# Rebalancing start-up loads and engine work, and reordering the hand-over from the shared expert to the routed experts

A Trainium2 kernel in raw Bass, reviewed for correctness before it was run.

## The reference

~~~python
import numpy as np
import jax
import jax.numpy as jnp
def _softmax(x, axis=-1):
    return jax.nn.softmax(x, axis=axis)
def _gelu(x):
    return jax.nn.gelu(x, approximate=True)
def _silu(x):
    return jax.nn.silu(x)
def _sigmoid(x):
    return jax.nn.sigmoid(x)
def _layernorm(x, axis=-1, eps=1e-05):
    m = jnp.mean(x, axis=axis, keepdims=True)
    v = jnp.var(x, axis=axis, keepdims=True)
    return (x - m) / jnp.sqrt(v + eps)
def _scatter_add(tgt, idx, src, axis=0):
    return tgt.at[idx].add(src)
def _segment_sum(src, seg, n):
    return jax.ops.segment_sum(src, seg, n)
kernel_name = 'mk_adaln_ffn_d2_seqx_r8_3db213'
def setup_inputs(seed: int=0):
    np.random.seed(seed)
    _w = jnp.asarray
    def _rec_inputs():
        import jax
        import jax.numpy as jnp
        _rk = jax.random.key(seed)
        x = -0.000125 + 0.9999 * jax.random.normal(jax.random.fold_in(_rk, 1), (128, 32, 256), jnp.float32)
        _lenS = 32 - jax.random.randint(jax.random.fold_in(_rk, 7), (128,), 0, max(1, 32 // 4) + 1, jnp.int32)
        _lenS2 = 32 - jax.random.randint(jax.random.fold_in(_rk, 8), (128,), 0, max(1, 32 // 4) + 1, jnp.int32)
        itok_B_0_7 = jax.random.randint(jax.random.fold_in(_rk, 11), (128,), 0, 8, jnp.int32)
        fside_8xS_0 = -0.00162727 + 0.0609077 * jax.random.normal(jax.random.fold_in(_rk, 12), (8, 32), jnp.float32)
        itok_B_0_6 = jax.random.randint(jax.random.fold_in(_rk, 13), (128,), 0, 7, jnp.int32)
        return (x, itok_B_0_7, fside_8xS_0, itok_B_0_6)
    x, itok_B_0_7, fside_8xS_0, itok_B_0_6 = _rec_inputs()
    def _L0_cond_setup():
        import jax, jax.numpy as jnp
        import numpy as np
        B, C, T = (64, 32, 256)
        D, N = (32, 8)
        key = jax.random.key(seed)
        k_x, k_s, k_w, k_b = jax.random.split(key, 4)
        scale = 1.0 / np.sqrt(C)
        x = jax.random.normal(k_x, (B, C, T), dtype=jnp.float32)
        subjects = jax.random.randint(k_s, (B,), 0, N, dtype=jnp.int64)
        weights = jax.random.normal(k_w, (N, C, D), dtype=jnp.float32) * scale
        bias = jax.random.normal(k_b, (N, D), dtype=jnp.float32) * scale
        return {'x': x, 'subjects': subjects, 'weights': weights, 'bias': bias}
    _L0_cond_all = _L0_cond_setup()
    _L0_cond_in = {k: v for k, v in _L0_cond_all.items() if k in ('weights',)}
    del _L0_cond_all
    def _L0_ffn_setup():
        import jax, jax.numpy as jnp
        import numpy as np
        TOP_K = 2
        ROUTE_SCALE = 1.0
        key = jax.random.key(seed)
        ks = jax.random.split(key, 8)
        B, S, D = (4, 256, 256)
        E, I = (8, 176)
        SI = 2 * I
        s = lambda d: 1.0 / np.sqrt(d)
        return {'x': jax.random.normal(ks[0], (B, S, D), jnp.float32), 'gate_w': jax.random.normal(ks[1], (E, D), jnp.float32) * s(D), 'w1': jax.random.normal(ks[2], (E, I, D), jnp.float32) * s(D), 'w2': jax.random.normal(ks[3], (E, D, I), jnp.float32) * s(I), 'w3': jax.random.normal(ks[4], (E, I, D), jnp.float32) * s(D), 'sw1': jax.random.normal(ks[5], (SI, D), jnp.float32) * s(D), 'sw2': jax.random.normal(ks[6], (D, SI), jnp.float32) * s(SI), 'sw3': jax.random.normal(ks[7], (SI, D), jnp.float32) * s(D)}
    _L0_ffn_all = _L0_ffn_setup()
    _L0_ffn_in = {k: v for k, v in _L0_ffn_all.items() if k in ('gate_w', 'w1', 'w2', 'w3', 'sw1', 'sw2', 'sw3')}
    del _L0_ffn_all
    def _L1_cond_setup():
        import jax, jax.numpy as jnp
        import numpy as np
        B, T, D_IN, D_OUT = (16, 256, 256, 256)
        N_ADAPTERS, RANK = (8, 16)
        key = jax.random.key(seed)
        k_x, k_w, k_a, k_b, k_s, k_idx = jax.random.split(key, 6)
        x = jax.random.normal(k_x, (B, T, D_IN), dtype=jnp.float32)
        W = jax.random.normal(k_w, (D_OUT, D_IN), dtype=jnp.float32) * (1.0 / np.sqrt(D_IN))
        A = jax.random.normal(k_a, (N_ADAPTERS, RANK, D_IN), dtype=jnp.float32) * 0.02
        Bm = jax.random.normal(k_b, (N_ADAPTERS, D_OUT, RANK), dtype=jnp.float32) * 0.02
        scalings = jnp.ones((N_ADAPTERS,), dtype=jnp.float32)
        adapter_idx = jax.random.randint(k_idx, (B,), 0, N_ADAPTERS, dtype=jnp.int32)
        return {'x': x, 'W': W, 'A': A, 'Bm': Bm, 'scalings': scalings, 'adapter_idx': adapter_idx}
    _L1_cond_all = _L1_cond_setup()
    _L1_cond_in = {k: v for k, v in _L1_cond_all.items() if k in ('W', 'A', 'Bm', 'scalings')}
    del _L1_cond_all
    def _L1_ffn_setup():
        import jax, jax.numpy as jnp
        import numpy as np
        BF16 = jnp.bfloat16
        E4M3 = jnp.float8_e4m3fn
        FEATURES = 256
        HIDDEN = 1024
        B, S = (4, 256)
        def _qdot(x, w, out_dtype=BF16):
            return jnp.dot(x.astype(E4M3), w.astype(E4M3), preferred_element_type=out_dtype)
        key = jax.random.key(seed)
        k1, k2, k3 = jax.random.split(key, 3)
        x = jax.random.normal(k1, (B, S, FEATURES), dtype=BF16)
        w_gating = jax.random.normal(k2, (2, FEATURES, HIDDEN), dtype=jnp.float32) / np.sqrt(FEATURES)
        w_linear = jax.random.normal(k3, (HIDDEN, FEATURES), dtype=jnp.float32) / np.sqrt(HIDDEN)
        return {'x': x, 'w_gating': w_gating, 'w_linear': w_linear}
    _L1_ffn_all = _L1_ffn_setup()
    _L1_ffn_in = {k: v for k, v in _L1_ffn_all.items() if k in ('w_gating', 'w_linear')}
    del _L1_ffn_all
    return {'x': x, 'itok_B_0_7': itok_B_0_7, 'fside_8xS_0': fside_8xS_0, 'itok_B_0_6': itok_B_0_6, 'L0_cond_weights': _L0_cond_in['weights'], 'L0_ffn_gate_w': _L0_ffn_in['gate_w'], 'L0_ffn_w1': _L0_ffn_in['w1'], 'L0_ffn_w2': _L0_ffn_in['w2'], 'L0_ffn_w3': _L0_ffn_in['w3'], 'L0_ffn_sw1': _L0_ffn_in['sw1'], 'L0_ffn_sw2': _L0_ffn_in['sw2'], 'L0_ffn_sw3': _L0_ffn_in['sw3'], 'L1_cond_W': _L1_cond_in['W'], 'L1_cond_A': _L1_cond_in['A'], 'L1_cond_Bm': _L1_cond_in['Bm'], 'L1_cond_scalings': _L1_cond_in['scalings'], 'L1_ffn_w_gating': _L1_ffn_in['w_gating'], 'L1_ffn_w_linear': _L1_ffn_in['w_linear']}
def reference(x, itok_B_0_7, fside_8xS_0, itok_B_0_6, L0_cond_weights, L0_ffn_gate_w, L0_ffn_w1, L0_ffn_w2, L0_ffn_w3, L0_ffn_sw1, L0_ffn_sw2, L0_ffn_sw3, L1_cond_W, L1_cond_A, L1_cond_Bm, L1_cond_scalings, L1_ffn_w_gating, L1_ffn_w_linear):
    import jax
    import jax.numpy as jnp
    def _L0_cond_ref(x, subjects, weights, bias):
        import jax, jax.numpy as jnp
        import numpy as np
        B, C, T = (64, 32, 256)
        D, N = (32, 8)
        w = weights[subjects]
        b = bias[subjects]
        out = jnp.einsum('bct,bcd->bdt', x, w)
        out = out + b[:, :, None]
        return out
    def _L0_ffn_ref(x, gate_w, w1, w2, w3, sw1, sw2, sw3):
        import jax, jax.numpy as jnp
        import numpy as np
        TOP_K = 2
        ROUTE_SCALE = 1.0
        B, S, D = x.shape
        E = gate_w.shape[0]
        xt = x.reshape(-1, D)
        T = xt.shape[0]
        scores = jax.nn.softmax((xt @ gate_w.T).astype(jnp.float32), axis=-1)
        top_w, top_idx = jax.lax.top_k(scores, TOP_K)
        top_w = (top_w * ROUTE_SCALE).astype(x.dtype)
        dense_w = jnp.zeros((T, E), x.dtype).at[jnp.arange(T)[:, None], top_idx].add(top_w)
        y = jnp.zeros_like(xt)
        for e in range(E):
            h = jax.nn.silu(xt @ w1[e].T) * (xt @ w3[e].T)
            y = y + dense_w[:, e:e + 1] * (h @ w2[e].T)
        z = jax.nn.silu(xt @ sw1.T) * (xt @ sw3.T) @ sw2.T
        return (y + z).reshape(B, S, D)
    def _L1_cond_ref(x, W, A, Bm, scalings, adapter_idx):
        import jax, jax.numpy as jnp
        import numpy as np
        B, T, D_IN, D_OUT = (16, 256, 256, 256)
        N_ADAPTERS, RANK = (8, 16)
        H = jnp.einsum('btd,od->bto', x, W)
        A_b = A[adapter_idx]
        B_b = Bm[adapter_idx]
        s_b = scalings[adapter_idx]
        xa = jnp.einsum('btd,brd->btr', x, A_b)
        delta = jnp.einsum('btr,bor->bto', xa, B_b)
        delta = jax.lax.stop_gradient(delta * s_b[:, None, None])
        return H + delta
    def _L1_ffn_ref(x, w_gating, w_linear):
        import jax, jax.numpy as jnp
        import numpy as np
        BF16 = jnp.bfloat16
        E4M3 = jnp.float8_e4m3fn
        FEATURES = 256
        HIDDEN = 1024
        B, S = (4, 256)
        def _qdot(x, w, out_dtype=BF16):
            return jnp.dot(x.astype(E4M3), w.astype(E4M3), preferred_element_type=out_dtype)
        ff_gate = _qdot(x, w_gating[0])
        gate_value = jax.nn.gelu(ff_gate)
        ff1 = _qdot(x, w_gating[1])
        activations = gate_value * ff1
        outputs = _qdot(activations, w_linear)
        return outputs
    x = x + _L0_ffn_ref(_L0_cond_ref(x, itok_B_0_7, L0_cond_weights, fside_8xS_0), L0_ffn_gate_w, L0_ffn_w1, L0_ffn_w2, L0_ffn_w3, L0_ffn_sw1, L0_ffn_sw2, L0_ffn_sw3)
    x = x + _L1_ffn_ref(_L1_cond_ref(x, L1_cond_W, L1_cond_A, L1_cond_Bm, L1_cond_scalings, itok_B_0_6), L1_ffn_w_gating, L1_ffn_w_linear)
    return x
_drawn_inputs = setup_inputs
def setup_inputs(seed=0):
    import zlib
    import numpy as np
    out = dict(_drawn_inputs(seed))
    spreads = {'L1_cond_scalings': (1.0, 0.2)}
    factors = {}
    for name, (base, spread) in spreads.items():
        noise = np.random.default_rng([zlib.crc32(name.encode()), seed]).standard_normal(out[name].shape)
        drawn = base * np.exp(spread * noise) if base else spread * noise
        out[name] = jnp.asarray(drawn.astype(out[name].dtype))
    for name, factor in factors.items():
        out[name] = (out[name] * factor).astype(out[name].dtype)
    return out
~~~

## The kernel before

This version passed the check below.

Parts that the change does not touch are left out, as marked.

~~~python
from contextlib import ExitStack
import numpy as np
import concourse.bass as bass
from concourse import mybir
F32 = mybir.dt.float32
F32R = mybir.dt.float32r
BF16 = mybir.dt.bfloat16
F16 = mybir.dt.float16
F8 = mybir.dt.float8e4
I32 = mybir.dt.int32
ALU = mybir.AluOpType
ACT = mybir.ActivationFunctionType
AX = mybir.AxisListType
P = 128
BATCH, CH, D = 128, 32, 256
TOK = BATCH * CH
TILES = TOK // P
GT = 4
GTOK = GT * P
GROUPS = TILES // GT
BPT = P // CH
E, INNER = 8, 176
SHARED = 2 * INNER
REST = INNER - P
LO_AT = 64
COLS = 32
HALF = GROUPS // 2
SC = 118
SCH = [(0, SC), (SC, SC), (2 * SC, SHARED - 2 * SC)]
KC = D // P
HID = 1024
HC = HID // P
SLOT_TILES = 2 * TILES + E
PAIRS = SLOT_TILES // 2
USED_TILES = 2 * TILES + E - 1
WORDS = SLOT_TILES // 8
W_STEPS = PAIRS // 2 - 2
WG_COLS = KC * 2 * HID // W_STEPS
WL_COLS = HC * D // W_STEPS
L1_PARTS = 4
WARM = 22
EARLY = GROUPS - 2
ENTRIES = 2 * TILES
FIRST_LANES = 36
POOL_PLACES = 28
MASKED = -1e30
C_ID, C_LOW, C_BLK, _, C_ADAPTER, _, C_DESC, C_EXCL, C_J = 0, 128, 256, 260, 261, 262, 264, 272, 336
C_PACK = C_J + P
C_TOKEN = C_PACK + SLOT_TILES
C_COLS = C_TOKEN + TILES
MIDDLE = TOK // 2
FP8_MAX = 240.0
LAST = ((0, 2, 6), (2, 3, 7), (3, 4, 5))
def tiles_of(i):
    return min(2, USED_TILES - 2 * i)
def adaln_ffn(nc, front_in, pick_in, adapters, consts, table, x, gate, sw13, sw2, rw13, rw2, l1w, scal, wgate, wlin, out, kept, slots_out):
# ... lines 57 to 61 left out
    with ctx:
# ... lines 63 to 69 left out
        def sem(name):
            return ctx.enter_context(nc.semaphore(name))
        def psum(name, shape, dt=F32):
            return ctx.enter_context(nc.psum_tensor(name, shape, dt))
# ... lines 74 to 219 left out
        S = {}
        def s(name):
            if name not in S:
                S[name] = sem(name)
            return S[name]
        for name in ("ids_in front_in pick_in table_in const_in shapes_in gate_in sw_in hot_ready rows_ready c_link c_prep out_ready bias_made bias_ready "
                     "cond_done xt_ready T_done xtT_ready gate_spread raw_done raw_kept logit_psum "
                     "m_sub m_exp r_ob r_rank r_digits r_lanes r_places r_listed r_perm r_expert sw_hi sw_split "
                     "r_equal r_scaled xs_hi xs_split g_done u_done sil_ready h_ready hh_ready hs_split z_done z_added "
                     "rw_hi rw_split "
                     "xr_T xr_hi xr_split up_done silr_ready hr_ready hr_T hr_hi hr_split y_done y_kept "
# ... lines 231 to 243 left out
        yg_in = [sem(f"yg_in{k}") for k in range(2)]
        o_out = [sem(f"o_out{k}") for k in range(2)]
        ident = cst[:, C_ID:C_ID + P]
        def picks(t0, t1):
            shape = [P, t1 - t0, CH, E]
            return (tabr[:, :, :].unsqueeze(1).broadcast_to(shape),
                    hot[:, t0:t1, :].unsqueeze(2).broadcast_to(shape))
        block = ctx.enter_context(nc.Block())
        @block.sync
        def _(sp):
            sp.dma_start(tabr[:, :, :].rearrange("p j e -> p (j e)"), table).then_inc(s("table_in"), 16)
            sp.dma_start(xres[:, 0:2, :], x_t[0][:, 0:2, :]).then_inc(x_first[0], 16)
            def load_x(g):
                sp.dma_start(xres[:, g * GT:(g + 1) * GT, :], x_t[g]).then_inc(x_in[g], 16)
            def load_expert(e):
                for raw, src in ((w13raw, rw13), (w2raw, rw2)):
                    sp.dma_start(raw[:, e, :], src[:, e, :]).then_inc(rw_in[e], 16)
            def keep(g):
                sp.wait_ge(s("xt_ready"), g * GT + GT)
                sp.dma_start(kept_t[g], xtr_of(g)).then_inc(kept_early if g < GROUPS - 2 else kept_late, 16)
            for g in range(1, 5):
                load_x(g)
            sp.dma_start(swst[:, :], sw13).then_inc(s("sw_in"), 16)
            sp.dma_start(sw2st[:, :], sw2).then_inc(s("sw_in"), 16)
            for g in range(5, GROUPS):
                load_x(g)
            for g in range(GROUPS - 2):
                keep(g)
            for g in range(GROUPS - 2, GROUPS):
                load_expert(g - GROUPS + 2)
                keep(g)
            load_expert(2)
            load_expert(3)
            for e in range(4, E):
                sp.wait_ge(s("u_done"), e - 3)
                load_expert(e)
            sp.wait_ge(s("r_perm"), 1)
            sp.wait_ge(s("u_done"), EARLY * 3)
            sp.wait_ge(s("xs_split"), EARLY + 1)
            sp.dma_start(l1st[:, :, :], l1w).then_inc(s("l1_in"), 16)
            def load_step(p):
                if p >= 2:
                    sp.wait_ge(s("w_cast"), p - 1)
                for st, src, cols in ((wgst, wgate, WG_COLS), (wlst, wlin, WL_COLS)):
                    sp.dma_start(st[:, p * cols:(p + 1) * cols], src[:, p * cols:(p + 1) * cols]).then_inc(st_in[p % 2], 16)
            for i in range(PAIRS):
                if i % 2 == 0 and i // 2 < W_STEPS:
                    load_step(i // 2)
                sp.wait_ge(s("y_kept"), i + 1)
                n = tiles_of(i)
                sp.dma_start(slots_out_t[:, 2 * i:2 * i + n, :], yr[:, i % 2].rearrange("p (j f) -> p j f", j=2)[:, 0:n]).then_inc(y_out[i % 2], 16)
            for k in range(2):
                sp.wait_ge(y_out[k], 16 * PAIRS // 2)
            sp.sem_inc(s("y_stored"), 1)
            for g in range(GROUPS - 1):
                sp.wait_ge(s("fin_ready"), g * 2 + 2)
                sp.dma_start(out_t[g], fin[:, g % 2]).then_inc(o_out[g % 2], 16)
            for n, (j0, j1, _) in enumerate(LAST):
                sp.wait_ge(s("last_ready"), n + 1)
                sp.dma_start(out_t[GROUPS - 1][:, j0:j1, :], fin[:, 1, j0:j1, :]).then_inc(o_out[1], 16)
            sp.wait_ge(o_out[0], 16 * GROUPS // 2)
            sp.wait_ge(o_out[1], 16 * (GROUPS // 2 - 1 + len(LAST)))
        @block.gpsimd
        def _(pool):
            pool.memset(onesb[:, :], 1.0).then_inc(s("c_prep"), 1)
            pool.memset(segm[:, :, :], 1.0).then_inc(s("c_prep"), 1)
            pool.wait_ge(s("c_prep"), 2)
            pool.memset(segm[:, :, 0:1], 0.0).then_inc(s("c_prep"), 1)
            pool.memset(gate4[:, :, :, :], 0.0).then_inc(s("gate_spread"), 1)
            pool.wait_ge(s("gate_in"), 32)
            pool.wait_ge(s("gate_spread"), 1)
            for m in range(HALF):
                pool.tensor_copy(gate4[:, :, m, m * E:(m + 1) * E], gatew[:, :, :]).then_inc(s("gate_spread"), 1)
            pool.wait_ge(s("sw_in"), 32)
            for k in range(KC):
                pool.tensor_copy(sw13h[:, k, :], swst[:, k * 2 * SHARED:(k + 1) * 2 * SHARED]).then_inc(s("sw_hi"), 1)
            def shared_x_hi(i):
                pool.wait_ge(s("xtT_ready"), i * 2 + 2)
                pool.tensor_copy(x_hi_of(i).rearrange("p a b -> p (a b)"), xT_of(i)[:, :, :].rearrange("p a b -> p (a b)")
                                 ).then_inc(s("xs_hi"), 1)
            shared_x_hi(0)
            pool.tensor_copy(sw2h[:, :, :].rearrange("p a b -> p (a b)"), sw2st[0:SC, :]).then_inc(s("sw_hi"), 1)
            shared_x_hi(1)
            pool.wait_ge(s("r_digits"), 1)
            for c in range(POOL_PLACES):
                t = c % TILES
                if c % 28 == 0:
                    pool.wait_ge(s("u_done"), (c // 28 + 1) * 3)
                pool.tensor_scalar(places[:, c, :], cst[:, C_J:C_J + SLOT_TILES], placef[:, c:c + 1],
                                   cst[:, C_TOKEN + t:C_TOKEN + t + 1], ALU.is_equal, ALU.mult).then_inc(s("r_places"), 1)
            pool.wait_ge(s("r_perm"), 1)
            pool.wait_ge(kept_early, 16 * (GROUPS - 2))
# ... lines 336 to 354 left out
            def final(g):
                for h in range(2):
                    pool.wait_ge(s("ob_ready"), g * 2 + h + 1)
                    if h == 0 and g >= 2:
                        pool.wait_ge(o_out[g % 2], 16 * (g // 2))
                    pool.tensor_tensor(fin[:, g % 2, 2 * h:2 * h + 2, :].rearrange("p a b -> p (a b)"),
# ... lines 361 to 373 left out
            pool.wait_ge(s("xm_T"), 1)
            gather_tile(1, 3)
            for g in range(GROUPS):
                if g >= 1:
                    final(g - 1)
                if g + 2 < GROUPS:
                    gather(g + 2)
        @block.scalar
        def _(act):
            act.dma_start(front[:, :], front_in).then_inc(s("front_in"), 16)
            act.dma_start(pick[:, :], pick_in).then_inc(s("pick_in"), 16)
            act.dma_start(xres[:, 2:GT, :], x_t[0][:, 2:GT, :]).then_inc(x_first[1], 16)
            act.dma_start(cst[:, 0:C_BLK], consts[:, 0:C_BLK]).then_inc(s("shapes_in"), 16)
            act.dma_start(gatew[:, :, :], gate).then_inc(s("gate_in"), 16)
            act.dma_start(cst[:, C_BLK:C_COLS], consts[:, C_BLK:C_COLS]).then_inc(s("const_in"), 16)
            act.dma_start(scl[:, :], scal).then_inc(s("gate_in"), 16)
            act.dma_start(idi[:, :], adapters.partition_broadcast(P)).then_inc(s("ids_in"), 16)
            def conditioned(i):
                if i == 0:
                    act.wait_ge(s("bias_ready"), 1)
                for b in range(BPT):
                    act.wait_ge(s("cond_done"), i * BPT + b + 1)
                    act.activation(xtr_of(i)[:, b, :], bank[b][:, 0:D], ACT.Identity,
                                   bias=bias[:, i * GT + b:i * GT + b + 1]).then_inc(s("xt_ready"), 1)
            def shared_x_hi(i):
                act.wait_ge(s("xtT_ready"), i * 2 + 2)
                act.wait_ge(s("xs_hi"), i)
                if i >= 2:
                    act.wait_ge(s("u_done"), (i - 1 if i <= EARLY else i) * 3)
# ... lines 403 to 422 left out
            def shared_silu(i, c, buffers=hidden_s):
                sil, b, rows = buffers[0], c % 2, SCH[c][1]
                act.wait_ge(s("g_done"), i * 3 + c + 1)
                if c >= 2:
                    act.wait_ge(s("h_ready"), i * 3 + c - 1)
                act.activation(sil[0:rows, b, :], bank[b][0:rows, :], ACT.Silu).then_inc(s("sil_ready"), 1)
            def shared_h_hi(i, c, buffers=hidden_s, first=False):
                _, hsf, hsh, _ = buffers
                b, rows = c % 2, SCH[c][1]
                act.wait_ge(s("h_ready"), i * 3 + c + 1)
                if c == 0 and not first:
                    act.wait_ge(s("z_done"), i * 2)
                act.activation(hsh[0:rows, c, :], hsf[0:rows, b, :], ACT.Copy).then_inc(s("hh_ready"), 1)
            def shared_act(i, buffers=hidden_s, chunks=range(3), between=()):
                for c in chunks:
                    shared_silu(i, c, buffers)
                    shared_h_hi(i, c, buffers)
                    if between:
                        token_places(*between[c])
            def routed_weight_hi(i):
                act.wait_ge(rw_in[i], 32)
                act.activation(w13h[:, i, :], w13raw[:, i, :], ACT.Copy)
                act.activation(w2h[:, i, :], w2raw[:, i, :], ACT.Copy).then_inc(s("rw_hi"), 1)
            act.wait_ge(s("sw_split"), KC)
            act.wait_ge(s("xt_ready"), TILES)
            act.wait_ge(s("bias_ready"), 2)
            routed_weight_hi(0)
            act.wait_ge(kept_early, 16 * (GROUPS - 2))
            shared_silu(0, 0)
            keep_raw(1)
            routed_weight_hi(1)
# ... lines 454 to 463 left out
            act.wait_ge(kept_late, 16 * 2)
            def token_places(c0, c1):
                for c in range(c0, c1):
                    t = c % TILES
                    act.wait_ge(s("r_equal"), c - POOL_PLACES + 1)
                    act.activation(places[:, c, :], places[:, c, :], ACT.Copy, scale=cst[:, C_TOKEN + t:C_TOKEN + t + 1]
                                   ).then_inc(s("r_scaled"), 1)
            shared_act(1)
# ... lines 472 to 576 left out
        def _(dve):
# ... lines 578 to 583 left out
            def one_hot_rows(t0, t1):
                shape = [P, t1 - t0, E]
                dve.tensor_tensor(hot[:, t0:t1, :], front[:, t0:t1].unsqueeze(2).broadcast_to(shape),
                                  front[:, TILES:].bitcast(F32).unsqueeze(1).broadcast_to(shape), ALU.is_equal
                                  ).then_inc(s("hot_ready"), 1)
            one_hot_rows(0, GT)
            selected = [0]
            def weigh_rows(t0, t1):
                link(dve.tensor_tensor(prod[:, 0:t1 - t0], *picks(t0, t1), ALU.mult))
            def add_rows(t0, t1):
                dve.tensor_reduce(wrow[:, t0:t1, :].rearrange("p t j -> p (t j)"),
# ... lines 595 to 597 left out
                dve.wait_ge(s("rows_ready"), selected[0])
            def shared_x_lo(i):
                dve.wait_ge(s("xs_hi"), i + 1)
                if i == EARLY:
                    dve.wait_ge(s("u_done"), EARLY * 3)
                elif i <= 1:
                    dve.wait_ge(s("raw_done"), 1)
                dve.tensor_tensor(x_lo_of(i).rearrange("p a b -> p (a b)"), xT_of(i)[:, :, :].rearrange("p a b -> p (a b)"),
                                  x_hi_of(i).bitcast(F32).rearrange("p a b -> p (a b)"), ALU.subtract).then_inc(s("xs_split"), 1)
            dve.wait_ge(s("table_in"), 16)
            dve.wait_ge(s("hot_ready"), 1)
            weigh_rows(0, GT)
            dve.wait_ge(s("pick_in"), 16)
            dve.tensor_scalar(hot_out[:, :], pick[:, 0:BATCH], pick[:, BATCH + CH:BATCH + CH + 1].bitcast(F32),
                              pick[:, BATCH + CH + 1:].bitcast(F32), ALU.is_equal, ALU.mult).then_inc(s("out_ready"), 1)
            add_rows(0, GT)
            one_hot_rows(GT, TILES)
            dve.wait_ge(s("hot_ready"), 2)
            def shared_weight_lo(k):
                dve.wait_ge(s("sw_hi"), k + 1)
                if k < KC:
                    dve.tensor_tensor(sw13l[:, k, :], swst[:, k * 2 * SHARED:(k + 1) * 2 * SHARED],
                                      sw13h[:, k, :].bitcast(F32), ALU.subtract).then_inc(s("sw_split"), 1)
                else:
                    dve.tensor_tensor(sw2l[:, :, :].rearrange("p a b -> p (a b)"), sw2st[0:SC, :],
                                      sw2h[:, :, :].bitcast(F32).rearrange("p a b -> p (a b)"), ALU.subtract
                                      ).then_inc(s("sw_split"), 1)
# ... lines 625 to 630 left out
            shared_weight_lo(2)
            dve.wait_ge(s("shapes_in"), 16)
            dve.wait_ge(s("const_in"), 16)
            dve.tensor_scalar(lowb[:, :], cst[:, C_LOW:C_LOW + P], -1.0, None, ALU.add)
            dve.tensor_copy(seq[:, :], cst[:, C_J:C_J + P])
            dve.wait_ge(s("gate_in"), 32)
            dve.wait_ge(s("ids_in"), 16)
            dve.tensor_scalar(amask[:, :], idi[:, :], cst[:, C_ADAPTER:C_ADAPTER + 1], scl[:, 0:1],
                              ALU.is_equal, ALU.mult)
            def shared_mul(i, chunks=range(3), buffers=hidden_s):
                for c in chunks:
                    hidden_mul(i, c, buffers)
                    hidden_lo(i, c, buffers)
            def hidden_mul(i, c, buffers=hidden_s):
# ... lines 645 to 650 left out
                dve.tensor_tensor(hsf[0:rows, b, :], sil[0:rows, b, :], bank[2 + b][0:rows, :],
                                  ALU.mult).then_inc(s("h_ready"), 1)
            def hidden_lo(i, c, buffers=hidden_s):
                _, hsf, hsh, hsl = buffers
                rows, b = SCH[c][1], c % 2
                dve.wait_ge(s("hh_ready"), i * 3 + c + 1)
                dve.tensor_tensor(hsl[0:rows, c, :], hsf[0:rows, b, :], hsh[0:rows, c, :].bitcast(F32),
                                  ALU.subtract).then_inc(s("hs_split"), 1)
            def add_shared(i, halves=range(2)):
                for h in halves:
                    dve.wait_ge(s("z_done"), i * 2 + h + 1)
# ... lines 662 to 705 left out
            dve.tensor_tensor_scan(upto[:, :, :].rearrange("p e t -> p (e t)"), segm[:, :, :].rearrange("p e t -> p (e t)"),
                                   ohb[:, :, :].rearrange("p e t -> p (e t)"), 0.0, ALU.mult, ALU.add).then_inc(s("r_ob"), 1)
            shared_x_lo(2)
            hidden_mul(1, 0)
# ... lines 710 to 764 left out
            link(dve.tensor_scalar(te3[:, :], te2[:, :], float(E - 1), None, ALU.min))
            link(dve.tensor_tensor(te2[:, :], te3[:, :], cst[0:1, C_PACK:C_PACK + SLOT_TILES], ALU.mult))
            link(dve.tensor_reduce(words[:, :], te2[:, :].rearrange("p (q m) -> p q m", m=8), AX.X, ALU.add))
            dve.tensor_copy(tword[:, :], words[:, :]).then_inc(s("r_expert"), 1)
# ... lines 769 to 771 left out
            hidden_mul(3, 0)
            add_shared(2, [0])
            hidden_lo(3, 0)
            add_shared(2, [1])
            dve.wait_ge(s("u_done"), 9)
            one_hot_places(28, 40)
# ... lines 778 to 786 left out
            hidden_mul(4, 0)
            add_shared(3, [0])
            hidden_lo(4, 0)
            add_shared(3, [1])
            dve.wait_ge(s("u_done"), 12)
            one_hot_lanes(FIRST_LANES, FIRST_LANES + 9)
            hidden_mul(4, 1)
            shared_x_lo(5)
            hidden_lo(4, 1)
            one_hot_lanes(FIRST_LANES + 9, FIRST_LANES + 18)
            hidden_mul(4, 2)
            one_hot_lanes(FIRST_LANES + 18, ENTRIES)
            hidden_lo(4, 2)
            routed_weight_lo(2)
            hidden_mul(5, 0)
            add_shared(4, [0])
            hidden_lo(5, 0)
            add_shared(4, [1])
            dve.wait_ge(s("r_listed"), 1)
            dve.tensor_scalar(perm[:, :], bank[5][:, 0:SLOT_TILES], float(MIDDLE), None, ALU.add).then_inc(s("r_perm"), 1)
            routed_weight_lo(3)
            routed_weight_lo(4)
            hidden_mul(5, 1)
            routed_weight_lo(5)
            hidden_lo(5, 1)
            hidden_mul(5, 2)
            routed_weight_lo(6)
            hidden_lo(5, 2)
            routed_weight_lo(7)
            def routed_x_lo(i, k):
                dve.wait_ge(s("xr_hi"), i + 1)
                n = tiles_of(i) * KC * P
                dve.tensor_tensor(xgl[:, k, 0:n], bank[3 - k][:, 0:n], xgh[:, k, 0:n].bitcast(F32),
                                  ALU.subtract).then_inc(s("xr_split"), 1)
            def routed_mul(i):
                for j in range(tiles_of(i)):
                    dve.wait_ge(s("silr_ready"), 2 * i + j + 1)
                    dve.tensor_tensor(hr[:, j, :], silr[:, j, 0:P], bank[j][:, INNER:INNER + P], ALU.mult)
                    dve.tensor_tensor(hr[:, 2, j * LO_AT:j * LO_AT + REST], silr[:, j, P:INNER], bank[j][:, INNER + P:2 * INNER],
                                      ALU.mult).then_inc(s("hr_ready"), 1)
            def routed_h_lo(i):
                dve.wait_ge(s("hr_hi"), 2 * i + 1)
                n = tiles_of(i)
                dve.tensor_tensor(hrl[:, 0:n, :], bank[4][:, 0:n * P].rearrange("p (a b) -> p a b", a=n),
                                  hrh[:, 0:n, 0, :].bitcast(F32), ALU.subtract).then_inc(s("hr_split"), 1)
                dve.wait_ge(s("hr_hi"), 2 * i + 2)
                spare = slice(LO_AT, LO_AT + REST)
                for j, own, other in ((0, slice(0, REST), spare), (1, spare, slice(0, REST)))[0:n]:
                    ins = dve.tensor_tensor(hrh[other, j, 1, :], bank[7][own, 0:P], hrh[own, j, 1, :].bitcast(F32), ALU.subtract)
                ins.then_inc(s("hr_split"), 1)
            dve.wait_ge(s("hs_split"), EARLY * 3)
            routed_x_lo(0, 0)
            routed_x_lo(1, 1)
            add_shared(EARLY - 1)
            link(dve.tensor_scalar(hr[:, 2, :], ident[:, 0:P], 0.0, None, ALU.mult))
            routed_mul(0)
            shared_x_lo(EARLY)
            def cast_step(p):
                dve.wait_ge(st_in[p % 2], 32 * (p // 2 + 1))
                at_g, at_l = p * WG_COLS, p * WL_COLS
                dve.tensor_scalar(wg8[:, :, :, :].rearrange("p a b c -> p (a b c)")[:, at_g:at_g + WG_COLS],
                                  wgst[:, at_g:at_g + WG_COLS], FP8_MAX, -FP8_MAX, ALU.min, ALU.max, saturate=False)
                dve.tensor_scalar(wl8[:, :, :].rearrange("p a b -> p (a b)")[:, at_l:at_l + WL_COLS],
                                  wlst[:, at_l:at_l + WL_COLS], FP8_MAX, -FP8_MAX, ALU.min, ALU.max, saturate=False
                                  ).then_inc(s("w_cast"), 1)
            def second_lo(q):
                dve.wait_ge(s("l1_hi"), q + 1)
                dve.tensor_tensor(l1l[:, q, :], l1st[:, q, :], l1h[:, q, :].bitcast(F32), ALU.subtract
                                  ).then_inc(s("l1_ready"), 1)
            for i in range(1, PAIRS - 1):
                routed_h_lo(i - 1)
                routed_x_lo(i + 1, (i + 1) % 2)
                routed_mul(i)
                if i % 2 == 0 and 2 <= i < 2 + 2 * W_STEPS:
                    cast_step((i - 2) // 2)
                if i % 2 == 1 and 5 <= i < 5 + 2 * L1_PARTS:
                    second_lo((i - 5) // 2)
            routed_h_lo(PAIRS - 2)
# ... lines 865 to 867 left out
            shared_x_lo(EARLY + 1)
            add_shared(EARLY)
            def combine_a(g, k, j):
                dve.scalar_tensor_tensor(ga[:, k, j, :], ga[:, k, j, :], prob[:, 0, bass.ds(g * GT + j, 1)],
                                         xres[:, bass.ds(g * GT + j, 1), :].rearrange("p a b -> p (a b)"),
                                         ALU.mult, ALU.add).then_inc(s("comb_a"), 1)
            def combine_b(g, k, j):
                dve.wait_ge(s("comb_a"), g * GT + j + 1)
                dve.scalar_tensor_tensor(xm[:, k, j, :], gb[:, k, j, :], prob[:, 1, bass.ds(g * GT + j, 1)],
                                         ga[:, k, j, :], ALU.mult, ALU.add).then_inc(s("comb_done"), 1)
            def gathered(g, k):
                dve.wait_ge(yg_in[k], g * 64 + 64 * k)
# ... lines 880 to 884 left out
            def xa_mask(g):
                nb = GT * BPT
                dve.wait_ge(s("xa_done"), g + 1)
                dve.tensor_tensor(xaf[:, :].rearrange("p (b c) -> p b c", b=nb), bank[4][:, :].rearrange("p (b c) -> p b c", b=nb),
                                  amask[:, bass.ds(g * nb, nb)].unsqueeze(2).broadcast_to([P, nb, CH]),
                                  ALU.mult).then_inc(s("xa_m"), 1)
            def xa_lo(g):
                dve.wait_ge(s("xa_hi"), g + 1)
# ... lines 893 to 898 left out
            def gated(g, c, first):
# ... lines 900 to 905 left out
                if c >= 1:
                    dve.wait_ge(s("act_ready"), g * HC + c)
                dve.tensor_tensor(actb[:, c % 4, :], gel[:, b, :], ff1[:, b, :], ALU.mult).then_inc(s("act_ready"), 1)
                if c >= 1:
                    to_act8(c - 1)
# ... lines 911 to 969 left out
        def _(pe):
# ... lines 971 to 974 left out
            def condition(i):
# ... lines 976 to 978 left out
                for b in range(BPT):
# ... lines 980 to 982 left out
                    for j in range(GT):
                        ins = pe.matmul(bank[b][j * CH:(j + 1) * CH, 0:D], wrow[rows, i * GT + j, :], xres[rows, i * GT + j, :],
                                        start=True, stop=True, tile_position=(b * CH, j * CH))
                    ins.then_inc(s("cond_done"), 1)
            def transpose_xt(i):
# ... lines 988 to 996 left out
            def router(i):
                h, m = i // HALF, i % HALF
                pe.wait_ge(s("xtT_ready"), i * 2 + 2)
                for c in range(KC):
                    for j in range(GT):
                        ins = pe.matmul(bank[4 + h][j * COLS:(j + 1) * COLS, 0:P], gate4[:, c, m, :],
                                        xT_of(i)[:, c, j * P:(j + 1) * P], start=(m == 0 and c == 0),
                                        stop=(m == HALF - 1 and c == KC - 1), tile_position=(0, j * COLS), skip_group_check=True)
                if m == HALF - 1:
                    ins.then_inc(s("raw_done"), 1)
# ... lines 1007 to 1010 left out
            def ones(n):
                for _ in range(n):
                    pe.matmul(bank[7][:, 0:P], onesb[:, :], onesb[:, :], start=True, stop=True)
            ones(WARM + WARM // 2)
            pe.wait_ge(s("out_ready"), 1)
            for j in range(GT):
                ins = pe.matmul(bank[5][j * CH:(j + 1) * CH, 0:TILES], pick[:, BATCH:BATCH + CH].bitcast(F32),
                                hot_out[:, j * TILES:(j + 1) * TILES], start=True, stop=True, tile_position=(0, j * CH))
            ins.then_inc(s("bias_made"), 1)
            ones(4)
            condition(0)
            ones(WARM // 2)
            pe.wait_ge(s("shapes_in"), 16)
            for i in range(GROUPS - 1):
                condition(i + 1)
                transpose_xt(i)
                if i == 1:
                    pe.wait_ge(s("gate_spread"), 1 + HALF)
                if i >= 1:
                    router(i - 1)
                if i == GROUPS - 2:
                    logits(0)
            def ranks():
                pe.wait_ge(s("r_ob"), 1)
                pe.matmul(bank[4][:, 0:TILES * E], lowb[:, :], ohb[:, :, :].rearrange("p e t -> p (e t)"),
                          start=True, stop=False, skip_group_check=True)
                pe.wait_ge(s("c_prep"), 3)
                pe.matmul(bank[4][:, 0:TILES * E], onesb[:, :], upto[:, :, :].rearrange("p e t -> p (e t)"),
# ... lines 1039 to 1041 left out
            def listed(c0, c1):
# ... lines 1043 to 1051 left out
                if c1 == ENTRIES:
                    ins.then_inc(s("r_listed"), 1)
            def shared_up(i, first=False, parts=range(6)):
                if parts[0] == 0:
                    pe.wait_ge(s("xs_split"), i + 1)
                for part in parts:
                    c, factor = part // 2, part % 2
                    r0, rows = SCH[c]
                    if c >= 2 or not first:
                        pe.wait_ge(s("h_ready" if factor else "sil_ready"), i * 3 + (c - 1 if c >= 2 else 0))
                    col = factor * SHARED + r0
                    for k in range(KC):
                        ins = three(bank[2 * factor + c % 2][0:rows, :], sw13h[:, k, col:col + rows],
                                    sw13l[:, k, col:col + rows], x_hi_of(i)[:, k, :], x_lo_of(i)[:, k, :], k == 0, k == KC - 1)
                    ins.then_inc(s("u_done" if factor else "g_done"), 1)
            def shared_down(i, buffers=hidden_s, first=False, chunks=range(3)):
                _, _, hsh, hsl = buffers
                if not first and chunks[0] == 0:
                    pe.wait_ge(s("z_added"), i * 2)
                for c in chunks:
                    rows = SCH[c][1]
                    pe.wait_ge(s("hs_split"), i * 3 + c + 1)
                    for j in range(GT):
                        ins = three(bank[6 + j // 2][:, (j % 2) * D:(j % 2 + 1) * D],
                                    hsh[0:rows, c, j * P:(j + 1) * P], hsl[0:rows, c, j * P:(j + 1) * P],
                                    sw2h[0:rows, c, :], sw2l[0:rows, c, :], c == 0 and j % 2 == 0, c == 2)
                        if c == 2 and j % 2 == 1:
                            ins.then_inc(s("z_done"), 1)
            transpose_xt(GROUPS - 1)
            router(GROUPS - 2)
            pe.wait_ge(s("sw_split"), KC)
            shared_up(0, True, parts=[0])
            router(GROUPS - 1)
            shared_up(0, True, parts=[1])
            logits(1)
            shared_up(0, True, parts=range(2, 6))
            pe.wait_ge(s("sw_split"), KC + 1)
            shared_down(0, first=True, chunks=range(2))
            shared_up(1, parts=range(2))
            shared_down(0, first=True, chunks=[2])
            ranks()
            for i in range(1, EARLY - 2):
                shared_up(i, parts=range(2, 6))
                shared_down(i, chunks=range(2))
                shared_up(i + 1, parts=range(2))
                shared_down(i, chunks=[2])
            shared_up(EARLY - 2, parts=range(2, 6))
            shared_down(EARLY - 2, chunks=range(2))
            shared_up(EARLY - 1, parts=[0])
            pe.wait_ge(s("m_sub"), 1)
            listed(0, 24)
            shared_up(EARLY - 1, parts=[1])
            listed(24, 44)
            shared_down(EARLY - 2, chunks=[2])
            listed(44, ENTRIES)
            shared_up(EARLY - 1, parts=range(2, 6))
            def routed_T(i, k, first=False):
                pe.wait_ge(xg_in[k], i * 16 - 16 * k + 16 * tiles_of(i))
# ... lines 1110 to 1146 left out
                    dst = bank[5 + k][:, j * D:(j + 1) * D]
                    both = w2h[0:LO_AT + REST, bass.ds(experts[j], 1), D:2 * D].rearrange("p a f -> p (a f)")
                    rest = w2l[0:LO_AT + REST, bass.ds(experts[j], 1), D:2 * D].rearrange("p a f -> p (a f)")
                    pe.matmul(dst, hrh[0:LO_AT + REST, j, 1, :], rest, start=False, stop=False, skip_group_check=True)
                    ins = pe.matmul(dst, hrh[0:LO_AT + REST, j, 1, :], both, start=False, stop=True, skip_group_check=True)
                ins.then_inc(s("y_done"), 1)
            def experts_of(q):
                word = pe.value_load(tword[0:1, q:q + 1], min_val=0, max_val=E ** 8 - 1)
                one = [(word // E ** m) % E for m in range(8)]
                return [one[m:m + 2] for m in range(0, 8, 2)]
            pe.wait_ge(s("r_expert"), 1)
            experts = experts_of(0)
            pe.wait_ge(s("h_ready"), EARLY * 3 - 1)
            routed_T(0, 0, True)
            shared_down(EARLY - 1, chunks=range(2))
            pe.wait_ge(s("h_ready"), EARLY * 3)
            routed_T(1, 1, True)
            shared_down(EARLY - 1, chunks=[2])
            pe.wait_ge(s("rw_split"), E)
            routed_up(0, 0, experts[0], True)
            for n in range(1, PAIRS):
                if n + 1 < PAIRS:
                    routed_T(n + 1, (n + 1) % 2)
                routed_hT(n - 1, n == 1)
                routed_up(n, n % 2, experts[n])
                if n % 4 == 3 and n + 1 < PAIRS:
                    experts += experts_of((n + 1) // 4)
                routed_down(n - 1, (n - 1) % 2, experts[n - 1], n <= 2)
            routed_hT(PAIRS - 1)
            shared_up(EARLY, parts=[0])
            routed_down(PAIRS - 1, 1, experts[PAIRS - 1])
            def mid_T(g, k, first=False, tiles=range(GT)):
# ... lines 1179 to 1206 left out
            def ffn_up(g, k, c, first):
# ... lines 1208 to 1212 left out
                for half, bk, done in ((0, b, "gate_done"), (1, 2 + b, "up2_done")):
# ... lines 1214 to 1216 left out
                    ins.then_inc(s(done), 1)
            def ffn_down(g, half, first, chunks=range(HC)):
                if chunks[0] == 0:
                    if not first:
                        pe.wait_ge(s("ob_ready"), g * 2)
                    elif half == 0:
                        pe.wait_ge(s("z_added"), 2 * GROUPS)
                pe.wait_ge(s("act8_ready"), g * HC + (chunks[-1] + 1 if half == 0 else HC))
                for c in chunks:
                    for j in range(2 * half, 2 * half + 2):
# ... lines 1227 to 1283 left out
def _constants():
# ... lines 1285 to 1295 left out
    return c
def _by_partition(a, parts=P):
    k = a.shape[-2] // parts
    a = a.reshape(*a.shape[:-2], k, parts, a.shape[-1])
    return np.moveaxis(a, -2, 0)
def kernel(x, itok_B_0_7, fside_8xS_0, itok_B_0_6, L0_cond_weights, L0_ffn_gate_w, L0_ffn_w1, L0_ffn_w2, L0_ffn_w3,
# ... lines 1302 to 1317 left out
    shapes = np.tile(np.arange(E, dtype=f), (P, 1))
    ins = {
        "front": np.concatenate([np.repeat(itok_B_0_7, CH).reshape(TILES, P).T,
                                 shapes.view(np.int32)], 1),
        "pick": np.concatenate([np.tile(subjects.transpose(1, 0, 2).reshape(1, BATCH), (E, 1)),
# ... lines 1323 to 1326 left out
        "table": np.tile(L0_cond_weights.transpose(1, 2, 0).reshape(CH, CH * E), (BPT, 1)),
# ... lines 1328 to 1340 left out
    for name, a in ins.items():
        a = np.ascontiguousarray(a)
        arrays[f"in_{name}"] = a
        args.append(nc.dram_tensor(f"in_{name}", a.shape, mybir.dt.from_np(a.dtype), kind="ExternalInput").ap())
    out = nc.dram_tensor("out_x", (TOK, D), F32, kind="ExternalOutput").ap()
    kept = nc.dram_tensor("kept", (TOK, D), F32).ap()
    slots_out = nc.dram_tensor("slots_out", (USED_TILES * P, D), F32).ap()
# ... lines 1348 to 1351 left out
~~~

## The change

The change shortens the start of the kernel by moving constant loads from the ScalarE queue to the sync queue and by building `hot_out` on GpSimd instead of VectorE. On TensorE it interleaves the last transpose, the last router step and the first shared-expert matmuls, so that each evacuation is hidden behind other work. Around the routed phase it runs `perm` and `routed_mul(0)` ahead of shared-expert additions, and it lets `shared_down(EARLY - 1)` itself supply the ordering for the first routed transposes. ScalarE also starts each `Silu` before scaling the next batch of `places`.

~~~diff
--- before.py
+++ after.py
@@ -252,8 +252,9 @@
         @block.sync
         def _(sp):
             sp.dma_start(tabr[:, :, :].rearrange("p j e -> p (j e)"), table).then_inc(s("table_in"), 16)
             sp.dma_start(xres[:, 0:2, :], x_t[0][:, 0:2, :]).then_inc(x_first[0], 16)
+            sp.dma_start(cst[:, 0:C_BLK], consts[:, 0:C_BLK]).then_inc(s("shapes_in"), 16)
             def load_x(g):
                 sp.dma_start(xres[:, g * GT:(g + 1) * GT, :], x_t[g]).then_inc(x_in[g], 16)
             def load_expert(e):
                 for raw, src in ((w13raw, rw13), (w2raw, rw2)):
@@ -266,8 +267,10 @@
             sp.dma_start(swst[:, :], sw13).then_inc(s("sw_in"), 16)
             sp.dma_start(sw2st[:, :], sw2).then_inc(s("sw_in"), 16)
             for g in range(5, GROUPS):
                 load_x(g)
+            sp.dma_start(cst[:, C_BLK:C_COLS], consts[:, C_BLK:C_COLS]).then_inc(s("const_in"), 16)
+            sp.dma_start(idi[:, :], adapters.partition_broadcast(P)).then_inc(s("ids_in"), 16)
             for g in range(GROUPS - 2):
                 keep(g)
             for g in range(GROUPS - 2, GROUPS):
                 load_expert(g - GROUPS + 2)
@@ -309,8 +312,11 @@
             pool.memset(segm[:, :, :], 1.0).then_inc(s("c_prep"), 1)
             pool.wait_ge(s("c_prep"), 2)
             pool.memset(segm[:, :, 0:1], 0.0).then_inc(s("c_prep"), 1)
             pool.memset(gate4[:, :, :, :], 0.0).then_inc(s("gate_spread"), 1)
+            pool.wait_ge(s("pick_in"), 16)
+            pool.tensor_scalar(hot_out[:, :], pick[:, 0:BATCH], pick[:, BATCH + CH:BATCH + CH + 1].bitcast(F32),
+                              pick[:, BATCH + CH + 1:].bitcast(F32), ALU.is_equal, ALU.mult).then_inc(s("out_ready"), 1)
             pool.wait_ge(s("gate_in"), 32)
             pool.wait_ge(s("gate_spread"), 1)
             for m in range(HALF):
                 pool.tensor_copy(gate4[:, :, m, m * E:(m + 1) * E], gatew[:, :, :]).then_inc(s("gate_spread"), 1)
@@ -382,13 +388,10 @@
         def _(act):
             act.dma_start(front[:, :], front_in).then_inc(s("front_in"), 16)
             act.dma_start(pick[:, :], pick_in).then_inc(s("pick_in"), 16)
             act.dma_start(xres[:, 2:GT, :], x_t[0][:, 2:GT, :]).then_inc(x_first[1], 16)
-            act.dma_start(cst[:, 0:C_BLK], consts[:, 0:C_BLK]).then_inc(s("shapes_in"), 16)
             act.dma_start(gatew[:, :, :], gate).then_inc(s("gate_in"), 16)
-            act.dma_start(cst[:, C_BLK:C_COLS], consts[:, C_BLK:C_COLS]).then_inc(s("const_in"), 16)
             act.dma_start(scl[:, :], scal).then_inc(s("gate_in"), 16)
-            act.dma_start(idi[:, :], adapters.partition_broadcast(P)).then_inc(s("ids_in"), 16)
             def conditioned(i):
                 if i == 0:
                     act.wait_ge(s("bias_ready"), 1)
                 for b in range(BPT):
@@ -435,11 +438,13 @@
                 act.activation(hsh[0:rows, c, :], hsf[0:rows, b, :], ACT.Copy).then_inc(s("hh_ready"), 1)
             def shared_act(i, buffers=hidden_s, chunks=range(3), between=()):
                 for c in chunks:
                     shared_silu(i, c, buffers)
+                    if between and c:
+                        token_places(*between[c - 1])
                     shared_h_hi(i, c, buffers)
-                    if between:
-                        token_places(*between[c])
+                if between:
+                    token_places(*between[-1])
             def routed_weight_hi(i):
                 act.wait_ge(rw_in[i], 32)
                 act.activation(w13h[:, i, :], w13raw[:, i, :], ACT.Copy)
                 act.activation(w2h[:, i, :], w2raw[:, i, :], ACT.Copy).then_inc(s("rw_hi"), 1)
@@ -606,11 +611,8 @@
                                   x_hi_of(i).bitcast(F32).rearrange("p a b -> p (a b)"), ALU.subtract).then_inc(s("xs_split"), 1)
             dve.wait_ge(s("table_in"), 16)
             dve.wait_ge(s("hot_ready"), 1)
             weigh_rows(0, GT)
-            dve.wait_ge(s("pick_in"), 16)
-            dve.tensor_scalar(hot_out[:, :], pick[:, 0:BATCH], pick[:, BATCH + CH:BATCH + CH + 1].bitcast(F32),
-                              pick[:, BATCH + CH + 1:].bitcast(F32), ALU.is_equal, ALU.mult).then_inc(s("out_ready"), 1)
             add_rows(0, GT)
             one_hot_rows(GT, TILES)
             dve.wait_ge(s("hot_ready"), 2)
             def shared_weight_lo(k):
@@ -800,11 +802,11 @@
             routed_weight_lo(2)
             hidden_mul(5, 0)
             add_shared(4, [0])
             hidden_lo(5, 0)
-            add_shared(4, [1])
             dve.wait_ge(s("r_listed"), 1)
             dve.tensor_scalar(perm[:, :], bank[5][:, 0:SLOT_TILES], float(MIDDLE), None, ALU.add).then_inc(s("r_perm"), 1)
+            add_shared(4, [1])
             routed_weight_lo(3)
             routed_weight_lo(4)
             hidden_mul(5, 1)
             routed_weight_lo(5)
@@ -836,11 +838,11 @@
                 ins.then_inc(s("hr_split"), 1)
             dve.wait_ge(s("hs_split"), EARLY * 3)
             routed_x_lo(0, 0)
             routed_x_lo(1, 1)
-            add_shared(EARLY - 1)
             link(dve.tensor_scalar(hr[:, 2, :], ident[:, 0:P], 0.0, None, ALU.mult))
             routed_mul(0)
+            add_shared(EARLY - 1)
             shared_x_lo(EARLY)
             def cast_step(p):
                 dve.wait_ge(st_in[p % 2], 32 * (p // 2 + 1))
                 at_g, at_l = p * WG_COLS, p * WL_COLS
@@ -1019,11 +1021,12 @@
             ins.then_inc(s("bias_made"), 1)
             ones(4)
             condition(0)
             ones(WARM // 2)
-            pe.wait_ge(s("shapes_in"), 16)
             for i in range(GROUPS - 1):
                 condition(i + 1)
+                if i == 0:
+                    pe.wait_ge(s("shapes_in"), 16)
                 transpose_xt(i)
                 if i == 1:
                     pe.wait_ge(s("gate_spread"), 1 + HALF)
                 if i >= 1:
@@ -1076,16 +1079,17 @@
                                     hsh[0:rows, c, j * P:(j + 1) * P], hsl[0:rows, c, j * P:(j + 1) * P],
                                     sw2h[0:rows, c, :], sw2l[0:rows, c, :], c == 0 and j % 2 == 0, c == 2)
                         if c == 2 and j % 2 == 1:
                             ins.then_inc(s("z_done"), 1)
-            transpose_xt(GROUPS - 1)
             router(GROUPS - 2)
             pe.wait_ge(s("sw_split"), KC)
             shared_up(0, True, parts=[0])
+            transpose_xt(GROUPS - 1)
+            shared_up(0, True, parts=[1])
             router(GROUPS - 1)
-            shared_up(0, True, parts=[1])
+            shared_up(0, True, parts=[2])
             logits(1)
-            shared_up(0, True, parts=range(2, 6))
+            shared_up(0, True, parts=range(3, 6))
             pe.wait_ge(s("sw_split"), KC + 1)
             shared_down(0, first=True, chunks=range(2))
             shared_up(1, parts=range(2))
             shared_down(0, first=True, chunks=[2])
@@ -1155,14 +1159,12 @@
                 one = [(word // E ** m) % E for m in range(8)]
                 return [one[m:m + 2] for m in range(0, 8, 2)]
             pe.wait_ge(s("r_expert"), 1)
             experts = experts_of(0)
-            pe.wait_ge(s("h_ready"), EARLY * 3 - 1)
+            shared_down(EARLY - 1, chunks=range(2))
             routed_T(0, 0, True)
-            shared_down(EARLY - 1, chunks=range(2))
-            pe.wait_ge(s("h_ready"), EARLY * 3)
+            shared_down(EARLY - 1, chunks=[2])
             routed_T(1, 1, True)
-            shared_down(EARLY - 1, chunks=[2])
             pe.wait_ge(s("rw_split"), E)
             routed_up(0, 0, experts[0], True)
             for n in range(1, PAIRS):
                 if n + 1 < PAIRS:
~~~

## The check

The check is the build for the chip, then a run in the instruction-level simulator with its race detector on. The run must end, and the outputs must be finite and agree with the reference within bounds. The ways it can end:

A. it passes
B. a data race: two accesses to the same memory (SBUF, PSUM or DRAM) that nothing orders, a PSUM bank conflict among them
C. a semaphore race: a wait that different increments can meet, or an increment or clear that is not ordered with a wait and can change what the wait sees
D. deadlock or hang: instructions wait on each other for ever, whether the build finds the cycle, the simulator stops, or the run times out
E. NaN or inf turns up in an output or on the way
F. wrong values: finite, but they differ from the reference by more than the check allows
G. a read of memory that was never written or still holds another tile's data, or an access out of bounds
H. the build refuses the kernel: no space, an operand or instruction that the hardware rules do not allow, or a check of the builder such as low-precision accumulation
I. the chip stops the program with an error

## The review, before the run

**Loads.** `shapes_in`, `const_in` and `ids_in` still receive one 16-increment each. The sync queue has no wait before these loads, so no cycle forms. TensorE waits on `shapes_in` before `transpose_xt(0)`; `condition(1)` ahead of it reads only `wrow` and `xres`. VectorE still waits on `const_in` and `ids_in`.

**`hot_out` on GpSimd.** It waits on `pick_in`, increments `out_ready` once, and TensorE waits for 1. GpSimd already runs the same is_equal/mult `tensor_scalar` for `places`. The int32 input is new on this engine and is a small risk. On VectorE, `weigh_rows` goes through `link`, so `add_rows` appears to stay ordered without the instruction between them.

**`shared_act` with `between`.** The old order required each `places` batch to precede the next `hidden_mul` on VectorE. For the first two batches the new order asks for less: the batch must precede that chunk's `hidden_lo`; the last batch stays where it was. The `r_scaled` counts and their order do not change. Safe.

**`perm` before `add_shared(4, [1])`.** `r_listed` comes from `listed(44, ENTRIES)`, which does not need that addition. `shared_down(5)` still waits for `z_added` >= 10. No deadlock.

**Removed `h_ready` waits.** `routed_T(0)` overwrites bank 3, last read by `hidden_mul(5, 1)`. `shared_down(5, chunks=range(2))` now runs first and waits for `hs_split` >= 17. That implies `hh_ready` 17, hence `h_ready` 17. Bank 2 follows the same way from 18. Both are covered, provided ScalarE does not wait for the second routed transpose before `shared_h_hi(5, 2)`.

**`shared_up(0, True, parts=[0])` before `transpose_xt(7)`.** It writes bank 0 with no bank wait of its own, because `first` skips it. `conditioned(7)` on ScalarE reads bank 0. Formerly `transpose_xt(7)` needed that group's ScalarE output first. Now the cover must come from `router(6)`, which waits for `xtT_ready` >= 14. That suffices if ScalarE evacuates transpose 6 after `conditioned(7)`, the natural order. The loop is not shown. Banks 2 and 1 are written after `transpose_xt(7)` and are safe.

**`add_shared(EARLY - 1)` after `routed_mul(0)`.** This place deserves the least trust.
- `shared_down(5)` leaves its second half in bank 7 (`bank[6 + j // 2]`), and `add_shared(5)` reads it on VectorE.
- `routed_hT(0)` writes the transposed remainder into the same bank; `routed_h_lo` reads it as `bank[7][own, 0:P]`.
- Before, `add_shared(5)` preceded `routed_mul(0)` on VectorE. Any wait for `hr_ready` = 2 therefore also covered the bank 7 read.
- Now `hr_ready` reaches 2 while both additions are still to run. TensorE can go from `routed_T(2)` straight to `routed_hT(0)`.
- An explicit wait for `z_added` >= 12 inside `routed_hT` would close this, and the change adds none.

The `first` flags are True for two trips of `routed_T` and `routed_down`, which have two buffers, and for one trip of `routed_up` and `routed_hT`, which have one. That pattern suggests they only skip trivially met reuse waits, as in `shared_down`. `ffn_down` does have an explicit `z_added` hand-over in its `first` branch, so such a wait is possible here too.

Bank 6 is safe either way. `routed_down(1)` needs `hr_split` from `routed_h_lo(1)`, which VectorE issues after the additions.

The Trainium skill's PSUM page says that TensorE writing a bank and quadrant while VectorE reads it is a collision, not a stall. The race detector should report it before any wrong value is compared. If the wait exists there is no cycle, since `routed_mul(0)` needs only `routed_up(0)`.

**Numerics.** Operands and accumulation orders are unchanged.

Chances: A 0.39, B 0.46, C 0.02, D 0.06, E 0.01, F 0.02, G 0.01, H 0.02, I 0.01.

Forecast: B

## The result

The version failed with a data race.

~~~text
PsumBankConflict: PSUM bank conflict (core 0): PE WRITE(bank7) and the earlier DVE READ(bank7) both use PSUM bank 7, partitions 0-31, and nothing orders them: the earlier instruction is DVE instruction #156 and engine PE is only synchronized with DVE instructions through #154. Two engines may not access one 2048-byte PSUM bank within the same 32-partition quadrant at the same time, reads included and whether or not their bytes overlap (here partitions 0-127 on DVE and 0-127 on PE): the bank is one single-ported RAM per partition and the hardware does not arbitrate. On trn2 the NEFF runs to completion and NRT reports TRAINIUM_NC_ERROR_TYPE_PSUM_COLLISION (NRT_EXEC_COMPLETED_WITH_ERR, code 1004), a colliding read can return corrupted data and a colliding Activation or DVE write is mostly dropped; measured for every pairing of a PE write, an Activation read or write and a DVE read or write in one block, clean across quadrants and across banks. Order the two with a semaphore wait, or put them on different banks. (neuron-cc's scheduler fences such pairs, in a pass concourse does not run; Tile serializes the accesses to each PSUM bank.)
Prior Instruction I-2458 : DVE TensorTensor wait:S[z_done]>=12 out=[dt.float32@xres_50_set+5632:[[8192, 128], [1, 512]]] in=[dt.float32@xres_50_set+5632:[[8192, 128], [1, 512]], dt.float32@bank7_set:[[512, 128], [1, 512]]] op=AluOpType.add  update:S[z_added]++1
Current Instruction I-4747 :  PE Matmult out=[dt.float32@bank7_set:[[512, 128], [1, 128]]] in=[dt.float32@cst_49_set:[[568, 128], [1, 128]], dt.float32@hr_94_set+256:[[384, 128], [1, 128]]] start_tensor_calc=True stop_tensor_calc=True is_transpose=True tile_size=(128, 128) tile_position=(0, 0)  update:S[hr_T]++1
~~~

## The repair

A later version passed the same check. Against the failing version:

~~~diff
--- before.py
+++ after.py
@@ -832,22 +832,22 @@
                 dve.tensor_tensor(hrl[:, 0:n, :], bank[4][:, 0:n * P].rearrange("p (a b) -> p a b", a=n),
                                   hrh[:, 0:n, 0, :].bitcast(F32), ALU.subtract).then_inc(s("hr_split"), 1)
                 dve.wait_ge(s("hr_hi"), 2 * i + 2)
                 spare = slice(LO_AT, LO_AT + REST)
                 for j, own, other in ((0, slice(0, REST), spare), (1, spare, slice(0, REST)))[0:n]:
                     ins = dve.tensor_tensor(hrh[other, j, 1, :], bank[7][own, 0:P], hrh[own, j, 1, :].bitcast(F32), ALU.subtract)
                 ins.then_inc(s("hr_split"), 1)
             dve.wait_ge(s("hs_split"), EARLY * 3)
             routed_x_lo(0, 0)
+            add_shared(EARLY - 1)
             routed_x_lo(1, 1)
             link(dve.tensor_scalar(hr[:, 2, :], ident[:, 0:P], 0.0, None, ALU.mult))
             routed_mul(0)
-            add_shared(EARLY - 1)
             shared_x_lo(EARLY)
             def cast_step(p):
                 dve.wait_ge(st_in[p % 2], 32 * (p // 2 + 1))
                 at_g, at_l = p * WG_COLS, p * WL_COLS
                 dve.tensor_scalar(wg8[:, :, :, :].rearrange("p a b c -> p (a b c)")[:, at_g:at_g + WG_COLS],
                                   wgst[:, at_g:at_g + WG_COLS], FP8_MAX, -FP8_MAX, ALU.min, ALU.max, saturate=False)
                 dve.tensor_scalar(wl8[:, :, :].rearrange("p a b -> p (a b)")[:, at_l:at_l + WL_COLS],
                                   wlst[:, at_l:at_l + WL_COLS], FP8_MAX, -FP8_MAX, ALU.min, ALU.max, saturate=False
                                   ).then_inc(s("w_cast"), 1)
~~~

## Which parts matter

Each of these was run through the same check:

- only the part of the repair at lines 841 to 841 (from `routed_x_lo(1, 1)`) of the failing version: failed with a data race, as before
- only the part of the repair at lines 844 to 844 (from `add_shared(EARLY - 1)`) of the failing version: deadlocked ("DeadlockException: Deadlock detected! / simulate(): machine quiescent with 23 timeline(s) still parked — deadlock: /   core 0 I-1273: parked on SemWait { wait: SyncWait { sync_type: semaphore, id: 158, ant_name: Some("y_done"), wait_mode: sem_ge_imm, wait_value: Some(2), wait_reg: None }, receive_overhead_ns: 8 }")

## Why

**The fault.** The change moved `add_shared(EARLY - 1)` on VectorE from before `routed_mul(0)` to after it. TensorE's permission to reuse bank 7 depended on the old order.

**The read.** `TOK` is 4096, so `TILES` is 32, `GROUPS` is 8, `EARLY` is 6, and the call is `add_shared(5)`. Its halves wait with `dve.wait_ge(s("z_done"), i * 2 + h + 1)`, for 11 and then 12. The message's prior instruction waits for `S[z_done]>=12`, reads all 512 columns of bank 7 and adds them into `xres`. It is the second half, whose sum `shared_down` left in `bank[6 + j // 2]` for the last two tiles.

**The write.** The current instruction is a TensorE transpose into columns 0 to 127 of bank 7. Its input is `hr` at offset 256 in rows of 384, which is `hr[:, 2, :]`, and it updates `hr_T`. `routed_mul` writes that slice and increments `hr_ready`.

**The order of events.** In the failing version VectorE issues `routed_mul(0)`, then half 0 of `add_shared(5)`, then half 1. The message puts half 1 at #156 and says TensorE is synchronized through #154. Counting back one instruction per half, #154 is the last multiply of `routed_mul(0)`. So TensorE had learned of the finished multiplies, but of neither addition. In its own order TensorE runs `routed_T(2)` and then `routed_hT(0, True)`, and there it may write bank 7 while the addition is still to read it.

Before the change, `add_shared(5)` stood ahead of `routed_mul(0)` on VectorE's queue. An increment from the later multiplies therefore covered the earlier read of bank 7. No separate semaphore was needed.

**The repair.** It is a move made of two parts: add the call after `routed_x_lo(0, 0)` and delete it after `routed_mul(0)`.
- Adding alone still failed with a data race, because the late call still reads bank 7 after the last `hr_ready` increment of `routed_mul(0)`.
- Deleting alone deadlocked, because `add_shared(5)` then never runs and `z_added` stays two short.

Both parts are needed. Together they cure the fault: the bank 7 read is again ahead of the increments that release TensorE. They do not merely silence the check.

The repair puts the call one step earlier than in the original, ahead of `routed_x_lo(1, 1)`. Nothing shows that this extra step is needed for correctness. The original place, after `routed_x_lo(1, 1)` and ahead of `routed_mul(0)`, should give the same cover (not run with the rest of this change).

The moved loads, `hot_out` on GpSimd, the `between` order on ScalarE, the earlier `perm` and the TensorE reordering are untouched by the repair. The later version passed with them, so none of them causes this failure by itself. Without the move, an explicit wait for `z_added` of 12 before `routed_hT(0)` writes bank 7 should also close it (not run).

**Not settled.** The body of `routed_hT` is left out, so its wait on `hr_ready` is inferred from the message's #154. In the deadlocked part, the printed waiter wants `y_done` of 2, which `routed_down` raises. Its engine is not named, and the instruction holding up TensorE is not printed. A wait on `z_added` before `routed_down(1)` writes bank 6 would fit, but that line is not shown.

## On a chip

Yes, when the two accesses overlap in time: the Trainium skill's PSUM page says that a TensorE write and a VectorE read on one bank and quadrant raise `PSUM_COLLISION`, the run completes with status 1004, and the read can return wrong data. If the transpose simply landed first, the addition would take transposed values in columns 0 to 127 instead of the shared-expert sum, which follows from the bytes in the message. How often the timing meets is not run.

## The review in hindsight

The forecast was right, and so was the place. The deciding step was "Now `hr_ready` reaches 2 while both additions are still to run." It came from asking what TensorE's wait had covered besides the data it names: the old order put the bank 7 read ahead of the multiplies, the new one behind them. The review also placed the shared sum's second half in bank 7 through `bank[6 + j // 2]` and found the other user in `bank[7][own, 0:P]`. The message confirms both the VectorE read and a TensorE write of bank 7, and that TensorE's cover stops two VectorE instructions before the second addition; that `hr_ready` is the semaphore behind that cover remains inferred.

It kept 0.39 for a pass because `routed_hT` might have held a wait on `z_added`. The body is left out, so that reserve was fair. The doubt over bank 0 under `transpose_xt(7)` did not come true: the later version keeps that order and passed.

## What to carry to other kernels

In this check a wait met by a VectorE instruction's increment also covered the VectorE instructions issued before that one, so moving an instruction past an increment can remove an ordering that no line names. When a PSUM reader is moved later on its own engine, find the next writer of that bank on another engine and see which increment releases it. If the moved read now stands behind that increment, put it back in front or make the writer wait for an increment raised by the read itself. Check by whole bank and quadrant, since overlapping bytes are not required for a collision.
